# A change to a kernel

A Trainium2 kernel in raw Bass. Each change is traced through the code before it is run; then its result is given, and at the end why.

## The inputs

From the reference program:

~~~python
kernel_name = 'mk_sandwich_d1_jaxref_r8_e312d3'
~~~

The reference program's inputs, by name, type and shape:

~~~text
L0_attn_x: float32 [16, 256, 128]
L0_attn_W_qkv: float32 [128, 384]
L0_attn_b_qkv: float32 [384]
L0_attn_W_out: float32 [128, 128]
L0_attn_b_out: float32 [128]
L0_ffn_Wfc_s: float32 [128, 512]
L0_ffn_bfc_s: float32 [512]
L0_ffn_Wproj_s: float32 [512, 128]
L0_ffn_bproj_s: float32 [128]
L0_ffn_Wr: float32 [128, 8]
L0_ffn_Wfc: float32 [8, 128, 512]
L0_ffn_bfc: float32 [8, 512]
L0_ffn_Wproj: float32 [8, 512, 128]
L0_ffn_bproj: float32 [8, 128]
~~~

## The kernel

This version passes the check below. Parts that the changes do not touch are left out, as marked.

~~~python
import struct
from contextlib import ExitStack
import concourse.bass as bass
from concourse import mybir
ALU = mybir.AluOpType
ACT = mybir.ActivationFunctionType
F32 = mybir.dt.float32
BF16 = mybir.dt.bfloat16
F32R = mybir.dt.float32r
I32 = mybir.dt.int32
U32 = mybir.dt.uint32
AX_X = mybir.AxisListType.X
P = 128
D = 128
H, E = 16, 8
L = 256
TILES = 4
STEP = TILES * P
HID = 512
CH = HID // P
NE = 8
BLK = 256
FEAT_EPS = 1e-4
# ... lines 24 to 26 left out
def bf16_parts(value):
    parts = []
    for _ in range(3):
        bits = struct.unpack("<I", struct.pack("<f", value))[0] & 0xFFFF0000
        parts.append(struct.unpack("<f", struct.pack("<I", bits))[0])
        value -= parts[-1]
    return parts
def sandwich_kernel(nc, x, w_qkv, b_qkv, w_out, b_out, wfc_s, bfc_s, wproj_s, bproj_s, wr, wfc, bfc, wproj,
# ... lines 35 to 38 left out
    NS = TOKENS // STEP
# ... lines 40 to 44 left out
    EARLY = -(-(2 * STEP * COUNTED - NE * (BLK - 1)) // BLK)
    LIST = TOKENS + BLK
    ROW = D + 1
    WROW = HID + CH * D + CH + D
    B1_AT = HID + CH * D
    B2_AT = B1_AT + CH
# ... lines 51 to 58 left out
    with ExitStack() as ctx:
        def sb(name, shape, dt=F32):
            return ctx.enter_context(nc.sbuf_tensor(name, shape, dt))
        def bank(name, shape, dt=F32):
            return ctx.enter_context(nc.psum_tensor(name, shape, dt))
        def sem(name):
            return ctx.enter_context(nc.semaphore(name))
        ident = sb("ident", [P, P])
        ones3 = sb("ones3", [P, P], BF16)
        head_ones = sb("head_ones", [P, H])
        before = sb("before", [P, P], BF16)
        ones_bf = sb("ones_bf", [P, P], BF16)
        iota8 = sb("iota8", [P, NE])
        list_base = sb("list_base", [P, NE])
        dest = sb("dest", [P, NS, 2, TILES], I32)
        neg_half = sb("neg_half", [P, NT // 2])
        ln_eps = sb("ln_eps", [P, TILES])
        minus_one = sb("minus_one", [P, TILES])
# ... lines 77 to 82 stand in the diff
        taken = [0]
        def early(*shape):
            size = 1
            for n in shape:
                size *= n
            part = shared[:, taken[0]:taken[0] + size]
            taken[0] += size
            if len(shape) == 2:
                return part.rearrange("p (a b) -> p a b", a=shape[0])
            if len(shape) == 3:
                return part.rearrange("p (a b c) -> p a b c", a=shape[0], b=shape[1])
            return part
# ... lines 95 to 101 left out
        w2s_sb = sb("w2s_sb", [P, CH, D])
        NBIAS = NE * CH + CH
# ... lines 104 to 109 left out
        bk_col, bv_col = bkv_col[:, 0:1], bkv_col[:, 1:2]
# ... lines 111 to 113 left out
        b12 = sb("b12", [P, NE, CH + D])
# ... lines 115 to 135 left out
        xn_t = early(STEP)
        e_qk = early(2, STEP)
        r_qk = early(2, STEP)
        q0 = early(STEP)
        KV = sb("KV", [P, E, STEP])
        vr = sb("vr", [P, E, STEP])
        KC = early(STEP)
        pden = early(STEP)
        rden = sb("rden", [P, TILES, H])
        rden8 = early(TILES, E, H)
        qn = early(STEP)
        Z = sb("Z", [P, E, STEP])
# ... lines 148 to 150 left out
        xt2 = sb("xt2", [P, STEP])
        hs = sb("hs", [P, CH, STEP])
# ... lines 153 to 199 left out
        bT = bank("bT", [P, STEP])
        bA = bank("bA", [P, STEP])
        bB = bank("bB", [P, STEP])
        bV = [bank(f"bV{n}", [P, STEP]) for n in range(2)]
        bO = bank("bO", [P, STEP])
        bS = bank("bS", [P, STEP])
        bH = bank("bH", [P, STEP])
        bK = bV[0]
        ps_den, ps_keep = bB[:, 0:TILES * H], bS[:].bitcast(BF16)
        def ps_lg(i):
            return (bS if isinstance(i, int) and i >= NS else bB)[:, 64:64 + TILES * NE]
        def ps_rank(i):
            return (bS if isinstance(i, int) and i >= NS else bH)[:, 128:128 + TILES * NE]
        blk_t = [bT[:, 0:BLK], bH[:, 0:BLK]]
        blk_h = [[bV[0], bV[1]], [bA, bB]]
        blk_y = [bO, bS]
        half_bank = [blk_y[(NB - 2) % 2], blk_y[(NB - 1) % 2]]
        def y_bank(b, m):
# ... lines 218 to 223 stand in the diff
            consts setup_pe setup_dve setup_act ln0_late k_first k_eps
            ln0_mv ln0_st ve0_ready pow0_done ln0_rstd xn_first keep_ready xn_ready t0_done xnt_ready q_mm k_mm v_mm q_read k_read v_ready qk_ready
            kv_prod kc_ready kv_sum p_ready den_done den_inv rden_ready exp_done qn_ready z0_ready z_ready z1_ready out_done
            ln1_st ln1_mv ve1_ready ve2_ready pow1_done pow2_done ln1_rstd attn_ready x1_ready sq_done ln2_rstd
            xn2_ready rows_ready t2_done xt2_ready
            fc_done w1s_hi w1s_lo xt2_rest xt2_lo gelu_done sh_done sh_read
            lg_done lg_read top_ready idx_ready hot_ready hot_both chosen_ready rank_done pair_red acc_red acc_ready
            place_ready placed_ready pos_ready scattered scattered_late
            pads_ready spare_in cnt_done cnt_read tab table_ready ends_ready tails_in
            blk_tp blk_xhi blk_whi blk_wlo blk_tr blk_fc blk_gelu blk_mm2 blk_yr
            half_mm2 half_yr diag_ready
            gate_exp gate_w fin_zero fin_sh fin_sum fin_st fin_mv fin_ve fin_pow fin_shift fin_n fin_done out_stored""".split()
# ... lines 236 to 270 left out
        def from_on(b, first):
            return not isinstance(b, int) or b >= first
        def store(sp, g):
            sp.wait_ge(s["fin_done"], g + 1)
            sp.dma_start(out_rows[g * STEP:(g + 1) * STEP, :].rearrange("(t p) d -> p t d", p=P),
                         SH[:, TILES * g:TILES * (g + 1)]).then_inc(s["out_stored"], 16)
        @block.sync
        def _(sp):
# ... lines 279 to 281 left out
            n = NE * CH
            sp.dma_start(bias_rows[0:n, :], bfc.rearrange("e (c p) -> (e c) p", p=P)).then_inc(s["bias_in"], 16)
            sp.dma_start(bias_rows[n:n + CH, :], bfc_s.rearrange("(c p) -> c p", p=P)).then_inc(s["bias_in"], 16)
            sp.dma_start(X[:, TILES:2 * TILES, :], xt(TILES, 2 * TILES)).then_inc(s["x_second"], 16)
            sp.wait_ge(s["consts"], 1)
            for k, src in enumerate((b_out, bproj_s)):
                sp.dma_start(bias_raw[0:96:32, k],
                             src.rearrange("(o d) -> o d", o=1).broadcast_to([3, D])).then_inc(s["rows_in"], 16)
# ... lines 290 to 294 left out
            def rotate(st):
                sp.wait_ge(s["v_ready"], st + 1)
                for d in range(1, E):
                    m = d * H
                    sp.dma_start(vr[0:P - m, d], vr[m:P, 0]).then_inc(vr_in[d // 2], 16)
                    sp.dma_start(vr[P - m:P, d], vr[0:m, 0]).then_inc(vr_in[d // 2], 16)
            def pack(e):
                sp.dma_start(packed[e, :, 0:HID], wfc[e]).then_inc(s["packed_w"], 16)
                sp.dma_start(packed[e, :, HID:B1_AT].rearrange("p (c n) -> p c n", c=CH),
                             wproj[e].rearrange("(c p) n -> p c n", p=P)).then_inc(s["packed_w"], 16)
            rotate(0)
            sp.dma_start(b12[:, :, CH:CH + D], bproj.rearrange("(o e) d -> o e d", o=1).broadcast_to([P, NE, D])
# ... lines 307 to 335 left out
            def load_block(b, n, turn):
# ... lines 337 to 341 left out
                if from_on(b, NBUF):
# ... lines 343 to 357 left out
            for g in range(SPLIT):
                for j in range(TILES):
                    at = 2 * (g * STEP + j * P)
# ... lines 361 to 363 left out
            for g in range(SPLIT, NS):
                sp.dma_start(Y[g // PER_Y][:, g % PER_Y].rearrange("p t k d -> p t (k d)"),
                             results[2 * g * STEP:2 * (g + 1) * STEP, :]
# ... lines 367 to 375 left out
        @block.gpsimd
        def _(pool):
            g = nc.gpsimd
            g.memset(bias_raw[:], 0.0).then_inc(s["consts"], 1)
            g.memset(bias3[:], 0.0)
            g.memset(ones3[:], 0.0)
            g.memset(ident[:], 0.0)
            g.memset(before[:], 1.0)
            g.memset(ones_bf[:], 1.0)
            g.memset(keep[:], 1.0)
            g.memset(neg_half[:], -0.5)
            g.memset(ln_eps[:], LN_EPS)
# ... lines 388 to 393 stand in the diff
            g.memset(one8[:], 1.0).then_inc(s["consts"], 1)
            pool.wait_ge(s["consts"], 2)
            g.affine_select(out=ident[:], in_=ident[:], compare_op=ALU.not_equal, fill=1.0, base=0,
                            pattern=[[-1, P]], channel_multiplier=1)
            g.memset(keep[:].rearrange("p (s l) -> p s l", l=L)[:, :, 0:1], 0.0)
            g.affine_select(out=before[:], in_=before[:], compare_op=ALU.is_gt, fill=0.0, base=0,
                            pattern=[[1, P]], channel_multiplier=-1).then_inc(s["consts"], 1)
            def root0(a, b, count):
                g.tensor_tensor(rstd0[:, a:b], ve0[:, a:b], neg_half[:, 0:b - a], ALU.pow
                                ).then_inc(s["pow0_done"], 1)
                pool.wait_ge(s["pow0_done"], count)
                g.tensor_tensor(shift0[:, a:b], neg_mean0[:, a:b], rstd0[:, a:b], ALU.mult
# ... lines 406 to 457 left out
            g.iota(dest[:], [[2 * STEP, NS], [1, 2], [2 * P, TILES]], base=0, channel_multiplier=2)
            g.iota(steps16[:], [[0, NE], [BLK, LIST // BLK - 1]], base=0, channel_multiplier=0,
                   allow_small_or_imprecise_dtypes=True)
            g.iota(bnum[:], [[1, NB], [0, NE]], base=0, channel_multiplier=0, allow_small_or_imprecise_dtypes=True)
            g.iota(b256[:], [[BLK, NB]], base=0, channel_multiplier=0,
                   allow_small_or_imprecise_dtypes=True).then_inc(s["consts"], 1)
            pool.wait_ge(s["rows_in"], 32)
            parts = [0]
            def bias_part_done(ins):
                parts[0] += 1
                ins.then_inc(s["bias_parts"], 1)
                pool.wait_ge(s["bias_parts"], parts[0])
            bias_part_done(g.tensor_copy(bias_f, bias_raw[:]))
            for n in range(3):
# ... lines 472 to 477 stand in the diff
                    bias_part_done(g.tensor_tensor(bias_f, bias_f, bias_part[n][:], ALU.subtract))
            def fill_pads():
                for k in range(0, PADS, 3):
                    ins = g.memset(pads[:, k:k + 3], 0.0)
                ins.then_inc(s["pads_ready"], 1)
                pool.wait_ge(s["pads_ready"], 1)
                g.iota(pads[:].bitcast(I32)[:, :, :, D:ROW], [[BLK, PADS], [P, 2], [0, 1]], base=PAIRS,
                       channel_multiplier=1).then_inc(s["pads_ready"], 1)
            def scatters(i, first, last):
                if first == 0:
                    pool.wait_ge(s["pos_ready"], i - 1)
# ... lines 489 to 500 left out
            def route_chosen(i):
                pool.wait_ge(s["hot_ready"], i - 1)
                if from_on(i, 3):
# ... lines 504 to 511 left out
            def route_placed(i):
                pool.wait_ge(s["place_ready"], i - 1)
                if from_on(i, 3):
                    pool.wait_ge(s["pos_ready"], i - 2)
                g.tensor_tensor(placed[:], onehot[:], place[:].unsqueeze(1).broadcast_to([P, 2, TILES, NE]),
# ... lines 517 to 520 left out
            def iteration(i, head, tail, nxt, routed):
                if tail:
# ... lines 523 to 527 left out
                if nxt and routed:
                    route_gaps(i)
                    route_chosen(i)
                if tail:
# ... lines 532 to 535 left out
                if nxt and routed:
# ... lines 537 to 539 left out
                if tail and not nxt:
                    inv_std2(i)
                if nxt:
                    pool.wait_ge(s["kv_sum"], 4 * i + 1)
                    pool.wait_ge(s["qn_ready"], i + 1)
                    if from_on(i, 1):
# ... lines 546 to 548 left out
                if nxt and routed:
                    route_placed(i)
                if tail and nxt:
# ... lines 552 to 554 left out
                if routed:
# ... lines 556 to 586 left out
        def _(act):
# ... lines 588 to 594 left out
            a.activation(neg_ident[:], ident[:], ACT.Copy, scale=-1.0)
            def normal(which, dst, src, ready, count, total=None):
                act.wait_ge(s[f"ln{which}_rstd"], count)
                alone(act)
                for j in range(TILES):
                    ins = a.activation(dst(j), src(j), ACT.Identity, bias=shift[:, which, j:j + 1],
                                       scale=rstd[:, which, j:j + 1],
                                       accum_out=None if total is None else total[:, j:j + 1])
# ... lines 603 to 606 left out
            def ln0_apply(st):
                act.wait_ge(s["ln0_rstd"], 3 if from_on(st, 4) else 2)
                act.wait_ge(s["t0_done"], st)
                alone(act)
                for j in range(TILES):
                    ins = a.activation(xn[:, j], Xt(st, j), ACT.Identity, bias=col(shift0, st, j),
                                       scale=col(rstd0, st, j))
                ins.then_inc(s["xn_ready"], 1)
            def ln0_first():
                act.wait_ge(s["ln0_rstd"], 1)
                for j in range(TILES):
                    a.activation(xn[:, j], Xt(0, j), ACT.Identity, bias=col(shift0, 0, j),
                                 scale=col(rstd0, 0, j)).then_inc(s["xn_first"], 1)
            def late_sums():
                act.wait_ge(x_in[1], 16)
                for j in range(NT // 2, NT):
                    ins = a.activation(SH[:, j], X[:, j], ACT.Identity,
                                       accum_out=sum0[:, j - NT // 2:j - NT // 2 + 1])
                ins.then_inc(s["ln0_late"], 1)
            def late_squares():
                act.wait_ge(s["ln0_late"], 2)
                for j in range(NT // 2, NT):
                    ins = a.activation(SH[:, j], X[:, j], ACT.Square, bias=neg_mean0[:, j:j + 1],
                                       accum_out=sq0[:, j - NT // 2:j - NT // 2 + 1])
                ins.then_inc(s["ln0_late"], 1)
            def squares_of_x1(i):
                act.wait_ge(s["x1_ready"], i)
                alone(act)
                for j in range(TILES):
                    ins = a.activation(attn[:, j], Xt(i - 1, j), ACT.Square, scale=float(D),
                                       bias=neg_sum2[:, j:j + 1], accum_out=sq2[:, j:j + 1])
                ins.then_inc(s["sq_done"], 1)
            def rows_to_project(st, again):
                act.wait_ge(s["t0_done"], st + 1)
                if again:
                    act.wait_ge(s["v_mm"], st)
                a.activation(xn_t[:], bT[:], ACT.Copy).then_inc(s["xnt_ready"], 1)
            def qk_maps(st, again):
                act.wait_ge(s["q_mm"], st + 1)
                if again:
                    act.wait_ge(s["qk_ready"], 2 * st)
# ... lines 648 to 653 stand in the diff
            def v_rows(st, again):
# ... lines 655 to 664 stand in the diff
                a.activation(e_qk[:, 0], bA[:], ACT.Exp, bias=bq_scaled[:], scale=E ** -0.5)
                a.activation(r_qk[:, 0], bA[:], ACT.Relu, bias=bq_scaled[:],
                             scale=E ** -0.5).then_inc(s["q_read"], 1)
                v_rows(0, False)
                act.wait_ge(s["k_mm"], 1)
                a.activation(e_qk[:, 1], bB[:], ACT.Exp, bias=bk_col).then_inc(s["k_first"], 1)
                a.activation(r_qk[:, 1], bB[:], ACT.Relu, bias=bk_col).then_inc(s["k_read"], 1)
            def setup_weights():
                act.wait_ge(s["setup_pe"], 3)
                for half, bank in enumerate((bO, bV[1])):
                    ins = a.activation(wout_rot[:, 4 * half:4 * half + 4],
                                       bank[:].rearrange("p (a d) -> p a d", a=4), ACT.Copy)
                ins.then_inc(s["setup_act"], 1)
                act.wait_ge(s["w_rest"], 48)
                a.activation(w1s_hi[:], w1s_sb[:], ACT.Copy).then_inc(s["w1s_hi"], 1)
            act.wait_ge(s["w_first"], 32)
            for m in range(3):
                ins = a.activation(wqkv_sb[:, m], wqkv_raw[:, m * D:(m + 1) * D].rearrange("p (h e) -> p e h", h=H),
                                   ACT.Copy)
            ins.then_inc(s["setup_act"], 1)
# ... lines 685 to 688 left out
            def gelus(st, first, last, banks=(bH,) * CH):
                for c in range(first, last):
                    act.wait_ge(s["fc_done"], CH * st + c + 1)
                    a.activation(hs[:, c], banks[c][:], ACT.Gelu_apprx_tanh,
                                 bias=bias_cols[:, NE * CH + c:NE * CH + c + 1]).then_inc(s["gelu_done"], 1)
            def shared_out(st):
                act.wait_ge(s["sh_done"], st + 1)
                a.activation(SH[:, bass.ds(TILES * st, TILES), :], bA[:].rearrange("p (t d) -> p t d", t=TILES),
                             ACT.Copy).then_inc(s["sh_read"], 1)
            def rows_of(i):
                act.wait_ge(s["xn2_ready"], i - 1)
                if from_on(i, 3) and not second_set(i):
                    act.wait_ge(s["scattered"], 16 * 2 * TILES * (min(i - 2, COUNTED) if isinstance(i, int) else i - 2))
                rows = rows_of_step[second_set(i)]
                for k in range(2):
                    a.activation(rows[:, k, :, 0:D], xn2[:], ACT.Copy)
                dst = dest[:, i - 2] if isinstance(i, int) else \
                    dest[:, bass.ds(i - 2, 1)].rearrange("p o k t -> p (o k) t")
                a.activation(rows[:].bitcast(I32)[:, :, :, D:ROW].rearrange("p k t o -> p k (t o)"), dst, ACT.Copy
                             ).then_inc(s["rows_ready"], 1)
            def rest_of_x(i):
                if from_on(i, 3):
                    act.wait_ge(s["fc_done"], CH * (i - 2))
                act.wait_ge(s["xt2_rest"], i - 1)
                a.activation(xt2_lo[:], bT[:], ACT.Copy).then_inc(s["xt2_lo"], 1)
            def attention_out(i):
                if from_on(i, 2):
                    act.wait_ge(s["sq_done"], i - 1)
                normal(1, lambda j: attn[:, j], lambda j: bO[:, j * D:(j + 1) * D], "attn_ready", i, attn_sum)
            def second_norm(i):
                if from_on(i, 2):
                    act.wait_ge(s["t2_done"], i - 1)
                    act.wait_ge(s["rows_ready"], i - 1)
                normal(2, lambda j: xn2[:, j], lambda j: Xt(i - 1, j), "xn2_ready", i)
            def second_input(i, bank=bT):
                act.wait_ge(s["t2_done"], i)
                a.activation(xt2[:], bank[:], ACT.Copy).then_inc(s["xt2_ready"], 1)
            def iteration(i, head, tail, nxt, routed):
                if not head:
                    rest_of_x(i)
                    rows_of(i)
                    gelus(i - 2, 0, CH, spread_h)
# ... lines 731 to 746 stand in the diff
                if from_on(i, 1):
                    act.wait_ge(s["exp_done"], i)
                a.activation(rden8[:], rden[:].unsqueeze(2).broadcast_to([P, TILES, E, H]), ACT.Copy
                             ).then_inc(s["rden_ready"], 1)
# ... lines 751 to 757 stand in the diff
                    squares_of_x1(i)
                if isinstance(i, int) and i == 0:
                    setup_weights()
                if routed:
                    shared_out(i - 2)
# ... lines 763 to 770 stand in the diff
                    second_norm(i)
                    act.wait_ge(s["t2_done"], i)
                    if from_on(i, 2):
                        act.wait_ge(s["fc_done"], CH * (i - 1))
                    a.activation(xt2_hi[:], bT[:], ACT.Copy)
                    second_input(i)
            all_iterations(act, iteration)
            def step(b, n, turn):
                at = b if isinstance(b, int) else -1
                if at == 0:
                    attention_out(NS)
                if not isinstance(b, int) or b < NB:
                    act.wait_ge(wb_in[n], 16 * turn(0) + 16)
                    if from_on(b, 2):
                        act.wait_ge(s["blk_fc"], b - 1)
                    a.activation(w_hi[n % 2][:], wb[n][:, 0:HID], ACT.Copy).then_inc(s["blk_whi"], 1)
# ... lines 787 to 791 left out
                if from_on(b, 1):
                    m = (n - 1) % NBUF
                    act.wait_ge(s["blk_fc"], b)
                    if from_on(b, 3):
                        act.wait_ge(s["blk_mm2"], b - 2)
                    for c in range(CH):
                        ins = a.activation(hb[m % 2][:, c],
                                           blk_h[m % 2][c // 2][:, (c % 2) * BLK:(c % 2 + 1) * BLK],
                                           ACT.Gelu_apprx_tanh, bias=wb[m][:, B1_AT + c:B1_AT + c + 1])
# ... lines 801 to 810 left out
            def shared_in(g):
                act.wait_ge(s["fin_zero"], CLEAR_ORDER.index(g) + 1)
                a.activation(fin_bank[g][:], SH[:, TILES * g:TILES * (g + 1)].rearrange("p t d -> p (t d)"),
                             ACT.Copy).then_inc(s["fin_sh"], 1)
            for c in range(CH):
                gelus(NS - 1, c, c + 1, late_h)
                shared_in(CLEAR_ORDER[c])
            for g in CLEAR_ORDER[CH:]:
                shared_in(g)
            for n in range(NS):
                m = n % 3
                act.wait_ge(s["fin_shift"], n + 1)
                for j in range(TILES):
                    ins = a.activation(SH[:, TILES * n + j], fin_bank[n][:, j * D:(j + 1) * D], ACT.Identity,
                                       bias=shift[:, m, j:j + 1], scale=rstd[:, m, j:j + 1])
# ... lines 826 to 828 left out
        def _(pe):
            t = nc.tensor
            def warm_up(n, bank=bH):
                for _ in range(n):
                    t.matmul(bank[:].rearrange("p (t d) -> p t d", t=TILES), zeros[:],
                             zeros[:].unsqueeze(1).broadcast_to([P, TILES, D]), start=True, stop=True)
            pe.wait_ge(s["consts"], 2)
            warm_up(6)
            pe.wait_ge(s["consts"], 3)
            pe.wait_ge(s["bias_in"], 48)
            pe.wait_ge(s["setup_dve"], 1)
            t.transpose(bS[:, 0:NBIAS], bias_rows[:], ident[0:NBIAS, 0:NBIAS])
            t.transpose(bS[:, 64:67], bqkv_rows[:].rearrange("r e h -> r (e h)"), ident[0:3, 0:3]
# ... lines 842 to 848 stand in the diff
                                   is_transpose=True, skip_group_check=True)
                ins.then_inc(s[done], 1)
            def add_bias(bank, which):
                t.matmul(bank[:].rearrange("p (t d) -> p t d", t=TILES), ones3[:],
                         bias3[:, which].unsqueeze(1).broadcast_to([P, TILES, D]), start=True, stop=False,
                         skip_group_check=True)
            def ln0_transposes(st):
                pe.wait_ge(s["xn_ready"], st)
                if from_on(st, 3):
                    pe.wait_ge(s["xt2_lo"], st - 2)
                transposes(xn, "t0_done")
            def project(st, again):
                pe.wait_ge(s["xnt_ready"], st + 1)
                if from_on(st, 3):
                    pe.wait_ge(s["sh_read"], st - 2)
                t.matmul(bA[:], w3[:, 0:D], xn_t[:], start=True, stop=True).then_inc(s["q_mm"], 1)
                if not again:
                    t.matmul(bH[:], w3[:, 2 * D:3 * D], xn_t[:], start=True, stop=True).then_inc(s["v_mm"], 1)
                if again:
# ... lines 868 to 875 stand in the diff
                ins = t.matmul(bT[:, j * P:(j + 1) * P], xn[:, j], ident[:], start=(j == 0), stop=True,
                               is_transpose=True, skip_group_check=True)
            ins.then_inc(s["t0_done"], 1)
            pe.wait_ge(s["setup_act"], 1)
            project(0, False)
            pe.wait_ge(s["setup_dve"], 3)
            w2t = wout_t[:].rearrange("p a e h -> p (a e h)")
            for d in range(E):
# ... lines 884 to 893 stand in the diff
                t.matmul(bank[:], lo, xt2_hi[:], start=False, stop=True).then_inc(s["fc_done"], 1)
            def proj(st, c):
                pe.wait_ge(s["gelu_done"], CH * st + c + 1)
                for j in range(TILES):
                    ins = t.matmul(bA[:, j * D:(j + 1) * D], hs[:, c, j * P:(j + 1) * P], w2s_sb[:, c],
# ... lines 899 to 905 stand in the diff
            def out_part(st, part):
                if part:
                    pe.wait_ge(s["z_ready"], 3 * st + part)
                else:
                    pe.wait_ge(s["z0_ready"], st + 1)
                if part == 1 and not (isinstance(st, int) and st == NS - 1):
                    pe.wait_ge(s["z1_ready"], st + 1)
                for d in ((0,), (1, 2, 3), (4, 5), (6, 7))[part]:
                    for j in range(TILES):
                        ins = t.matmul(bO[:, j * D:(j + 1) * D], Z[:, d, j * P:(j + 1) * P], wout_rot[:, d],
                                       start=False, stop=True, skip_group_check=True)
                if part == 3:
                    ins.then_inc(s["out_done"], 1)
            def logits(i):
                if isinstance(i, int) and i == NS:
                    pe.wait_ge(s["kv_sum"], 4 * NS)
                elif isinstance(i, int) and i > NS:
                    pe.wait_ge(s["acc_ready"], i - 2)
                else:
                    pe.wait_ge(s["k_read"], i + 1)
                for j in range(TILES):
                    ins = t.matmul(ps_lg(i)[:, j * NE:(j + 1) * NE], xt2[:, j * P:(j + 1) * P], wr_sb[:],
                                   start=True, stop=True)
                ins.then_inc(s["lg_done"], 1)
            def ranks(i):
                pe.wait_ge(s["chosen_ready"], i - 1)
                rk = ps_rank(i).rearrange("p (t e) -> p t e", t=TILES)
                t.matmul(ps_rank(i), before[:], chosen[:].rearrange("p t e -> p (t e)"), start=True,
                         stop=False, skip_group_check=True)
                for j in range(TILES - 1):
                    n = TILES - 1 - j
                    t.matmul(rk[:, j + 1:, :], ones_bf[:],
                             chosen[:, j, :].unsqueeze(1).broadcast_to([P, n, NE]), start=False, stop=False,
                             skip_group_check=True)
                t.matmul(rk, ones_bf[:], chosen_acc[:].unsqueeze(1).broadcast_to([P, TILES, NE]), start=False,
                         stop=True, skip_group_check=True).then_inc(s["rank_done"], 1)
            def rest_of_x(i):
                pe.wait_ge(s["xt2_ready"], i)
                t.matmul(bT[:], neg_ident[:], xt2_hi[:], start=False, stop=True, skip_group_check=True
                         ).then_inc(s["xt2_rest"], 1)
            def iteration(i, head, tail, nxt, routed):
                again = from_on(i, 1)
                ga = from_on(i, 3)
                if isinstance(i, int) and i == 2:
                    pe.wait_ge(s["w1s_lo"], 1)
                if not head:
                    pe.wait_ge(s["xt2_ready"], i - 1)
                    logits(i)
                    proj_bias(i - 2)
                    pe.wait_ge(s["xt2_lo"], i - 1)
                    pe.wait_ge(s["kv_prod"], E // 2 * NS)
                    pe.wait_ge(s["qn_ready"], NS)
                    pe.wait_ge(s["place_ready"], i - 2)
                    pe.wait_ge(s["cnt_read"], 1)
                    for c in range(CH):
                        fc(i - 2, c, True, spread_h[c])
                    ranks(i)
                    for c in range(CH):
                        proj(i - 2, c)
# ... lines 965 to 977 stand in the diff
                    pe.wait_ge(s["p_ready"], i + 1)
                    if routed:
                        pe.wait_ge(s["lg_read"], i - 1)
                    t.matmul(ps_den, ones3[:], eps3[:].broadcast_to([P, TILES * H]), start=True, stop=False,
                             skip_group_check=True)
                    for j in range(TILES):
                        ins = t.matmul(ps_den[:, j * H:(j + 1) * H], pden[:, j * P:(j + 1) * P], head_ones[:],
# ... lines 985 to 995 stand in the diff
                        ins = t.transpose(bB[:, j * P:(j + 1) * P],
                                          rden8[:, j].rearrange("p e h -> p (e h)"), ident[:])
                    ins.then_inc(s["exp_done"], 1)
                if nxt:
# ... lines 1000 to 1006 stand in the diff
                    pe.wait_ge(s["attn_ready"], i)
                else:
# ... lines 1009 to 1014 stand in the diff
                    t.matmul(bB[:, 0:NE], ones_bf[:], chosen_acc[:], start=True, stop=True
                             ).then_inc(s["cnt_done"], 1)
                out_part(i, 0)
# ... lines 1018 to 1034 stand in the diff
                t.matmul(bS[:, 0:NE], ones_bf[:], chosen_acc[:], start=True, stop=False, skip_group_check=True)
                for j in range(TILES):
                    ins = t.matmul(bS[:, 0:NE], ones_bf[:], chosen[:, j, :], start=False, stop=True,
                                   skip_group_check=True)
                ins.then_inc(s["cnt_done"], 1)
            def rows_turned(b, n, turn):
                pe.wait_ge(xb_in[n], 16 * turn(0) + 16)
                if from_on(b, 2):
                    pe.wait_ge(s["blk_tr"], b - 1)
                for c in range(2):
                    ins = t.transpose(blk_t[n % 2][:, c * P:(c + 1) * P], xb[n][:, c, 0:D], ident[:])
                ins.then_inc(s["blk_tp"], 1)
            def first_layer(b, n, turn):
# ... lines 1048 to 1050 left out
                if from_on(b, 3):
# ... lines 1052 to 1055 left out
                for c in range(CH):
# ... lines 1057 to 1062 left out
            def second_layer(b, n):
                m = (n - 2) % NBUF
                pe.wait_ge(s["blk_gelu"], b - 1)
                if from_on(b, 4):
# ... lines 1067 to 1074 left out
                for r in range(2):
# ... lines 1076 to 1080 left out
                    for c in range(CH):
                        ins = t.matmul(bank_y[:, r * D:(r + 1) * D], hb[m % 2][:, c, r * P:(r + 1) * P],
                                       wb[m][:, HID + c * D:HID + (c + 1) * D],
                                       start=(c == 0 and (halves or r == 0)), stop=True, skip_group_check=True)
# ... lines 1085 to 1087 left out
            def step(b, n, turn):
# ... lines 1089 to 1099 left out
                if from_on(b, 1) and (not isinstance(b, int) or b - 1 < NB):
                    first_layer(b, n, turn)
                if at == 3:
                    pe.wait_ge(s["xt2_ready"], NS)
                    logits(NS + 1)
                if at == 4:
                    ranks(NS + 1)
                    total()
                if from_on(b, 2):
                    second_layer(b, n)
            over_blocks(pe, step, extra=2)
            def cleared(g):
                t.matmul(fin_bank[g][:].rearrange("p (t d) -> p t d", t=TILES), zeros[:],
                         zeros[:].unsqueeze(1).broadcast_to([P, TILES, D]), start=True, stop=False,
                         skip_group_check=True).then_inc(s["fin_zero"], 1)
            def routed_in(g):
# ... lines 1116 to 1119 left out
                for j in range(TILES):
                    if g < SPLIT:
                        pe.wait_ge(y_part[TILES * g + j], 16)
                    for k in range(2):
                        ins = t.matmul(fin_bank[g][:, j * D:(j + 1) * D], diag[:, TILES * g + j, k],
                                       Y[g // PER_Y][:, g % PER_Y, j, k], start=False, stop=True,
                                       skip_group_check=True)
# ... lines 1127 to 1129 left out
            for c in range(CH):
# ... lines 1131 to 1134 left out
            for c in range(CH):
                proj(NS - 1, c)
                cleared(CLEAR_ORDER[c + 1])
            for g in CLEAR_ORDER[CH + 1:]:
# ... lines 1139 to 1143 left out
        def _(dve):
# ... lines 1145 to 1181 left out
            v.tensor_copy(b12[:, :, 0:CH], bias_cols[:, 0:NE * CH].rearrange("p (e c) -> p e c", e=NE))
# ... lines 1183 to 1197 left out
            def prod(i, pair):
                if pair == 0 and from_on(i, 1):
                    dve.wait_ge(s["z1_ready"], i)
                dve.wait_ge(vr_in[pair], (64 if pair else 32) * (i + 1))
                v.tensor_tensor(KV[:, 2 * pair:2 * pair + 2], bK[:].unsqueeze(1).broadcast_to([P, 2, STEP]),
                                vr[:, 2 * pair:2 * pair + 2], ALU.mult).then_inc(s["kv_prod"], 1)
# ... lines 1204 to 1207 left out
            def zed(i, part):
# ... lines 1209 to 1214 left out
                v.tensor_tensor(Z[:, first:first + n], KV[:, first:first + n],
                                qn[:].unsqueeze(1).broadcast_to([P, n, STEP]), ALU.mult).then_inc(s["z_ready"], 1)
# ... lines 1217 to 1219 left out
            def route_top(i):
                dve.wait_ge(s["lg_read"], i - 1)
                if from_on(i, 3):
# ... lines 1223 to 1233 left out
            def route_hot(i):
                dve.wait_ge(s["top_ready"], 2 * TILES * (i - 1))
                v.tensor_tensor(onehot[:], topi[:, :, 0:2].rearrange("p t k -> p k t").unsqueeze(3)
                                .broadcast_to([P, 2, TILES, NE]),
                                iota8[:].unsqueeze(1).unsqueeze(1).broadcast_to([P, 2, TILES, NE]),
                                ALU.is_equal).then_inc(s["hot_ready"], 1)
            def route_chosen(i):
                dve.wait_ge(s["hot_ready"], i - 1)
                if from_on(i, 3):
# ... lines 1243 to 1248 left out
            def route_place(i):
                dve.wait_ge(s["rank_done"], i - 1)
                v.tensor_tensor(place[:], ps_rank(i).rearrange("p (t e) -> p t e", t=TILES),
                                list_base[:].unsqueeze(1).broadcast_to([P, TILES, NE]),
                                ALU.add).then_inc(s["place_ready"], 1)
            def route_placed(i):
# ... lines 1255 to 1259 left out
                v.tensor_tensor(placed[:], onehot[:], place[:].unsqueeze(1).broadcast_to([P, 2, TILES, NE]),
                                ALU.mult).then_inc(s["placed_ready"], 1)
            def route_pos(i):
                dve.wait_ge(s["placed_ready"], i - 1)
                if from_on(i, 3) and not second_set(i):
                    dve.wait_ge(s["scattered"], 16 * 2 * TILES * (min(i - 2, COUNTED) if isinstance(i, int) else i - 2))
                pos = pos_of_step[second_set(i)]
                with nc.allow_low_precision(reason="one term of each sum is a row number, the others are zero"):
# ... lines 1268 to 1282 left out
            def list_blocks(counts, compare):
                link(v.tensor_tensor(full16[:], counts.unsqueeze(2).broadcast_to([1, NE, M]), steps16[:], compare))
                link(v.tensor_reduce(nblk[:], full16[:], AX_X, ALU.add))
            def block_experts(first, last, ends_of):
                k = last - first
                link(v.tensor_tensor(past[:, 0:k], bnum[:, 0:k], ends_of.unsqueeze(1).broadcast_to([1, k, NE]),
# ... lines 1289 to 1291 left out
            def block_rows(first, last):
                k, at = last - first, tabf[:, NB + first:NB + last]
                link(v.tensor_tensor(pastj[:, 0:k], past[:, 0:k], jump[:].unsqueeze(1).broadcast_to([1, k, NE]),
# ... lines 1295 to 1325 left out
            def iteration(i, head, tail, nxt, routed):
                again = from_on(i, 1)
                alone_here = routed and not nxt
# ... lines 1329 to 1334 left out
                    sums_of(1, lambda j: bO[:, j * D:(j + 1) * D])
                    mean_var(1, i)
                    route(i)
                    return
                if head and not again:
                    dve.wait_ge(s["q_read"], 1)
                    v.scalar_tensor_tensor(out=q0[:], in0=e_qk[:, 0], scalar=1.0, in1=r_qk[:, 0],
                                           op0=ALU.min, op1=ALU.add).then_inc(s["qk_ready"], 1)
                    dve.wait_ge(s["k_first"], 1)
                    v.tensor_scalar(e_qk[:, 1], e_qk[:, 1], 1.0, FEAT_EPS, ALU.min, ALU.add
                                    ).then_inc(s["k_first"], 1)
                    dve.wait_ge(s["k_read"], 1)
# ... lines 1347 to 1358 stand in the diff
                    dve.wait_ge(s["kc_ready"], i + 1)
                    if again:
                        dve.wait_ge(s["den_done"], i)
                    v.scalar_tensor_tensor(out=pden[:], in0=q0[:], scalar=FEAT_EPS, in1=KC[:], op0=ALU.add,
                                           op1=ALU.mult).then_inc(s["p_ready"], 1)
                    prod(i, 0)
                    prod(i, 1)
                if tail:
                    dve.wait_ge(s["out_done"], i)
                    sums_of(1, lambda j: bO[:, j * D:(j + 1) * D])
                if alone_here:
                    logits_in(i)
                if tail:
                    mean_var(1, i)
                if routed:
# ... lines 1374 to 1379 left out
                if routed:
# ... lines 1381 to 1383 left out
                if head:
                    dve.wait_ge(s["den_done"], i + 1)
                    if again:
# ... lines 1387 to 1393 left out
                if head:
                    dve.wait_ge(s["exp_done"], i + 1)
                    v.scalar_tensor_tensor(out=qn[:], in0=q0[:], scalar=FEAT_EPS, in1=bB[:], op0=ALU.add,
                                           op1=ALU.mult).then_inc(s["qn_ready"], 1)
                    prod(i, 3)
                if routed:
# ... lines 1400 to 1402 left out
                if not nxt:
                    count(1)
                if head:
                    dve.wait_ge(s["qn_ready"], i + 1)
                    if again:
                        dve.wait_ge(s["out_done"], i)
                    if not nxt:
# ... lines 1410 to 1413 left out
                    if routed and nxt:
# ... lines 1415 to 1419 left out
                if not nxt:
# ... lines 1421 to 1437 left out
            def both_gates(n):
# ... lines 1439 to 1443 left out
                v.tensor_tensor(dst, ident[:].unsqueeze(1).broadcast_to([P, 2, P]), w.broadcast_to([P, 2, P]),
                                ALU.mult).then_inc(s["diag_ready"], 1)
            def step(b, n, turn):
                if not isinstance(b, int) or b < NB:
                    dve.wait_ge(s["blk_tp"], b + 1)
                    if from_on(b, 2):
# ... lines 1450 to 1466 left out
                if from_on(b, 2):
# ... lines 1468 to 1473 left out
                    if from_on(b, NBUF + 2):
# ... lines 1475 to 1482 left out
                    else:
                        v.tensor_tensor(yb[m][:], y_bank(b, m)[:, 0:2 * D].rearrange("p (r d) -> p r d", r=2),
                                        wb[m][:, B2_AT:WROW].unsqueeze(1).broadcast_to([P, 2, D]),
# ... lines 1486 to 1538 left out
~~~

## The check

Each version is built for the chip and then run in the instruction-level simulator with its race detector on. The run must end, and the outputs must be finite and agree with the reference within bounds. A version can fail by a data race, a semaphore race, a deadlock, NaN or inf, wrong values, a read of memory that it has not written, or a refusal by the build. The simulator fills memory that was never written with NaN and refuses most reads of bytes that still belong to an earlier tile.

## Change 1, to the kernel above

~~~diff
--- before.py
+++ after.py
@@ -77,6 +77,7 @@
         keep = sb("keep", [P, STEP], BF16)
         zeros = sb("zeros", [P, P], BF16)
         eps3 = sb("eps3", [P, 1], BF16)
+        feat3 = sb("feat3", [P, 1], BF16)
         neg_ident = sb("neg_ident", [P, P], F32R)
         shared = sb("shared", [P, NT * 2 * P])
         diag = shared[:].rearrange("p (n k d) -> p n k d", n=NT, k=2)
@@ -218,6 +219,7 @@
             return bO if isinstance(b, int) and b == 3 else blk_y[m % 2]
         late_h = [bH, bV[1], bV[0], bB]
         CLEAR_ORDER = [0, 6, 3, 2, 1, 4, 5]
+        pair_h = [bH, bV[1], bH, bV[1]]
         spread_h = [bH, bV[0], bV[1], bB]
         fin_bank = [bT, bB, bV[0], bV[1], bO, bS, bH, bA]
         names = """waited x_first x_second w_first w_rest bias_in rows_in b2_in bias_parts packed_w packed_b
@@ -388,6 +390,7 @@
             g.memset(minus_one[:], -1.0)
             g.memset(zeros[:], 0.0)
             g.memset(eps3[:], 0.0)
+            g.memset(feat3[:], 0.0)
             g.memset(chosen_acc[:], 0.0)
             g.memset(cum_done[:], 0.0)
             g.memset(done[:], 0.0)
@@ -472,6 +475,7 @@
                 row = slice(32 * n, 32 * n + 1)
                 bias_part_done(g.memset(ones3[row, :], 1.0))
                 bias_part_done(g.memset(eps3[row, :], bf16_parts(DEN_EPS)[n]))
+                bias_part_done(g.memset(feat3[row, :], bf16_parts(FEAT_EPS)[n]))
                 bias_part_done(g.tensor_copy(bias_part[n][:], bias_f))
                 bias_part_done(g.tensor_copy(bias3[row], bias_part[n][row]))
                 if n < 2:
@@ -648,6 +652,7 @@
                 a.activation(e_qk[:, 0], bA[:], ACT.Exp, bias=bq_scaled[:], scale=E ** -0.5)
                 a.activation(r_qk[:, 0], bA[:], ACT.Relu, bias=bq_scaled[:],
                              scale=E ** -0.5).then_inc(s["q_read"], 1)
+                v_rows(st, again)
                 act.wait_ge(s["k_mm"], st + 1)
                 a.activation(e_qk[:, 1], bB[:], ACT.Exp, bias=bk_col)
                 a.activation(r_qk[:, 1], bB[:], ACT.Relu, bias=bk_col).then_inc(s["k_read"], 1)
@@ -655,10 +660,7 @@
                 act.wait_ge(s["v_mm"], st + 1)
                 if again:
                     act.wait_ge(s["kv_prod"], E // 2 * st)
-                a.activation(vr[:, 0], (bA if again else bH)[:], ACT.Identity, bias=bv_col).then_inc(s["v_ready"], 1)
-            def k_plus_eps(st):
-                act.wait_ge(s["k_read"], st + 1)
-                a.activation(r_qk[:, 1], r_qk[:, 1], ACT.Copy, bias=FEAT_EPS).then_inc(s["k_eps"], 1)
+                a.activation(vr[:, 0], (bV[1] if again else bH)[:], ACT.Identity, bias=bv_col).then_inc(s["v_ready"], 1)
             def first_maps():
                 act.wait_ge(s["setup_dve"], 2)
                 act.wait_ge(s["q_mm"], 1)
@@ -731,16 +733,15 @@
                     return
                 if routed and nxt:
                     rest_of_x(i)
-                    gelus(i - 2, 0, 1)
                     act.wait_ge(s["lg_done"], i - 1)
                     if from_on(i, 3):
                         act.wait_ge(s["top_ready"], 2 * TILES * (i - 2))
                     a.activation(lg[:], ps_lg(i).rearrange("p (t e) -> p t e", t=TILES), ACT.Copy
                                  ).then_inc(s["lg_read"], 1)
-                    gelus(i - 2, 1, 3)
+                    gelus(i - 2, 0, 3, pair_h)
                 elif routed:
                     rest_of_x(i)
-                    gelus(i - 2, 0, 3)
+                    gelus(i - 2, 0, 3, pair_h)
                 if tail:
                     attention_out(i)
                 act.wait_ge(s["den_inv"], i + 1)
@@ -751,7 +752,7 @@
                 if nxt:
                     ln0_apply(i + 1)
                 if routed:
-                    gelus(i - 2, 3, 4)
+                    gelus(i - 2, 3, 4, pair_h)
                 if nxt:
                     rows_to_project(i + 1, True)
                 if tail:
@@ -763,8 +764,6 @@
                     rows_of(i)
                 if nxt:
                     qk_maps(i + 1, True)
-                    v_rows(i + 1, True)
-                    k_plus_eps(i + 1)
                 if isinstance(i, int) and i == 0:
                     late_squares()
                 if tail:
@@ -842,7 +841,8 @@
                         ).then_inc(s["setup_pe"], 1)
             pe.wait_ge(s["w_first"], 32)
             t.transpose(bO[:, 0:D], wout_sb[:], ident[:]).then_inc(s["setup_pe"], 1)
-            warm_up(3)
+            warm_up(2)
+            warm_up(1, bK)
             def transposes(src, done, bank=bT):
                 for j in range(TILES):
                     ins = t.matmul(bank[:, j * P:(j + 1) * P], src[:, j], ident[:], start=(j == 0), stop=True,
@@ -868,8 +868,11 @@
                     pe.wait_ge(s["qn_ready"], st)
                 t.matmul(bB[:], w3[:, D:2 * D], xn_t[:], start=True, stop=True).then_inc(s["k_mm"], 1)
                 if again:
-                    pe.wait_ge(s["q_read"], st + 1)
-                    t.matmul(bA[:], w3[:, 2 * D:3 * D], xn_t[:], start=True, stop=True).then_inc(s["v_mm"], 1)
+                    if from_on(st, 3):
+                        pe.wait_ge(s["gelu_done"], CH * (st - 2))
+                    if isinstance(st, int) and st == 1:
+                        pe.wait_ge(s["setup_act"], 2)
+                    t.matmul(bV[1][:], w3[:, 2 * D:3 * D], xn_t[:], start=True, stop=True).then_inc(s["v_mm"], 1)
             w3 = wqkv_sb[:].rearrange("p m e h -> p (m e h)")
             for j in range(TILES):
                 pe.wait_ge(s["xn_first"], j + 1)
@@ -884,10 +887,12 @@
                 dst = (bO, bV[1])[d // 4][:, (d % 4) * D:(d % 4 + 1) * D]
                 ins = t.transpose(dst, w2t[:, d * H:d * H + D], ident[:])
             ins.then_inc(s["setup_pe"], 1)
-            pe.wait_ge(s["bias_parts"], 15)
-            def fc(st, c, again, bank=bH):
-                if again or c >= 1:
-                    pe.wait_ge(s["gelu_done"], CH * st + (c if bank is bH else 0))
+            pe.wait_ge(s["bias_parts"], 18)
+            def fc(st, c, again, bank):
+                if bank is pair_h[c] and c >= 2:
+                    pe.wait_ge(s["gelu_done"], CH * st + c - 1)
+                elif again:
+                    pe.wait_ge(s["gelu_done"], CH * st)
                 hi, lo = [part[:, c * P:(c + 1) * P] for part in (w1s_hi, w1s_lo)]
                 t.matmul(bank[:], hi, xt2_lo[:], start=True, stop=False)
                 t.matmul(bank[:], hi, xt2_hi[:], start=False, stop=False)
@@ -899,7 +904,13 @@
                                    start=False, stop=True, skip_group_check=True)
                 if c == CH - 1:
                     ins.then_inc(s["sh_done"], 1)
+            def k_plus_eps(st):
+                pe.wait_ge(s["qk_ready"], 2 * st + 1)
+                t.matmul(bK[:], ones3[:], feat3[:].broadcast_to([P, STEP]), start=False, stop=True,
+                         skip_group_check=True).then_inc(s["k_eps"], 1)
             def proj_bias(st):
+                if isinstance(st, int) and st + 2 < NS or not isinstance(st, int):
+                    pe.wait_ge(s["q_read"], st + 3)
                 if from_on(st, 1):
                     pe.wait_ge(s["sh_read"], st)
                 add_bias(bA, 1)
@@ -965,13 +976,14 @@
                     return
                 if routed:
                     pe.wait_ge(s["xt2_ready"], i - 1)
+                    logits(i)
                     proj_bias(i - 2)
                     pe.wait_ge(s["xt2_lo"], i - 1)
                     if ga:
                         pe.wait_ge(s["place_ready"], i - 2)
-                    fc(i - 2, 0, ga)
-                    logits(i)
-                    fc(i - 2, 1, ga)
+                    fc(i - 2, 0, ga, pair_h[0])
+                    pe.wait_ge(s["v_ready"], i + 1)
+                    fc(i - 2, 1, ga, pair_h[1])
                     proj(i - 2, 0)
                 if head:
                     pe.wait_ge(s["k_read"], i + 1)
@@ -985,11 +997,12 @@
                                        start=False, stop=True, skip_group_check=True)
                     ins.then_inc(s["den_done"], 1)
                 if routed:
-                    fc(i - 2, 2, ga)
-                if routed:
+                    fc(i - 2, 2, ga, pair_h[2])
                     proj(i - 2, 1)
-                    fc(i - 2, 3, ga)
+                    fc(i - 2, 3, ga, pair_h[3])
                     proj(i - 2, 2)
+                    pe.wait_ge(s["gelu_done"], CH * (i - 2) + 3)
+                    ranks(i)
                 if head:
                     pe.wait_ge(s["rden_ready"], i + 1)
                     for j in range(TILES):
@@ -1000,7 +1013,6 @@
                     ln0_transposes(i + 1)
                 if routed:
                     proj(i - 2, 3)
-                    ranks(i)
                 if nxt:
                     project(i + 1, True)
                 if again:
@@ -1009,6 +1021,7 @@
                     pe.wait_ge(s["setup_act"], 2)
                 add_bias(bO, 0)
                 if not nxt:
+                    pe.wait_ge(s["gelu_done"], CH * (NS - 2))
                     warm_up(6, bV[1])
                     pe.wait_ge(s["acc_ready"], COUNTED)
                     pe.wait_ge(s["qn_ready"], NS)
@@ -1018,17 +1031,17 @@
                 if not nxt:
                     warm_up(8, bV[1])
                 out_part(i, 1)
+                if nxt:
+                    k_plus_eps(i + 1)
                 if tail:
                     if nxt:
                         pe.wait_ge(s["xnt_ready"], i + 2)
                     pe.wait_ge(s["xn2_ready"], i)
                     transposes(xn2, "t2_done")
                 out_part(i, 2)
-                if tail and not nxt:
+                if tail:
                     rest_of_x(i)
                 out_part(i, 3)
-                if tail and nxt:
-                    rest_of_x(i)
             pe.wait_ge(s["w_rest"], 48)
             all_iterations(pe, iteration)
             def total():
@@ -1347,12 +1360,14 @@
                     dve.wait_ge(s["k_first"], 2)
                     v.tensor_tensor(bK[:], e_qk[:, 1], r_qk[:, 1], ALU.add).then_inc(s["qk_ready"], 1)
                 elif head:
-                    dve.wait_ge(s["k_eps"], i)
+                    dve.wait_ge(s["k_read"], i + 1)
                     for half, dst in ((1, bK), (0, q0)):
                         v.scalar_tensor_tensor(out=dst[:], in0=e_qk[:, half], scalar=1.0, in1=r_qk[:, half],
                                                op0=ALU.min, op1=ALU.add).then_inc(s["qk_ready"], 1)
                 if head:
                     dve.wait_ge(s["qk_ready"], 2 * i + 2)
+                    if again:
+                        dve.wait_ge(s["k_eps"], i)
                     v.tensor_tensor_scan(KC[:], keep[:], bK[:], 0.0, ALU.mult,
                                          ALU.add).then_inc(s["kc_ready"], 1)
                 if head:
~~~

### Trace

1. The hunks, in order.
- New SBUF tile `feat3` [P,1] BF16.
- New list `pair_h = [bH, bV[1], bH, bV[1]]`.
- Pool memsets `feat3`, then writes its rows 0, 32 and 64 with three more `bias_part_done` increments.
- ACT `qk_maps` calls `v_rows` between the q and k maps. V is read from bV[1], and the ACT `k_plus_eps` goes.
- ACT gelus use `pair_h`, and gelu 0 moves behind the logits copy.
- The last of three PE warm-ups goes to bK (bV[0]).
- `project` sends V to bV[1] with new waits, and `bias_parts` 15 becomes 18.
- `fc` takes its bank as an argument, with new gelu waits.
- PE `k_plus_eps` accumulates into bK, and `proj_bias` waits on `q_read`.
- PE `logits`, `ranks` and `rest_of_x` move earlier.
- DVE waits on `k_read`, and later on `k_eps`.

2. Constants. The old `bias_parts` count is 1 + 3·4 + 2 = 15, and three more make 18, the value PE awaits. `feat3` is zero outside three rows, `ones3` is one in those rows, and the bf16 parts sum to FEAT_EPS. Contraction therefore gives FEAT_EPS at every output. Both operands are bf16 and the output is a 512-column fp32 bank, which is legal. The memset precedes the row writes on Pool with `consts` and later waits between. The tile adds two payload bytes per partition.

3. Does `start=False` into bK add, or overwrite K? By the Trainium skill's PSUM page, a matmul without the first flag adds where the written bit is set, and DVE writes leave bits alone. `warm_up(1, bK)` covers all 128 partitions and 512 columns and sets every bit. Setup transposes then go to bO and bV[1]. V at step 0 goes to bH, and `fc` in steady state uses bH and bV[1]. bV[0] next receives a start matmul through `spread_h` at i = NS, after the last `k_plus_eps(NS-1)`. The bits hold, so K + eps results.

4. Values of the handshake. DVE step 0 makes `qk_ready` 1 (q0) and 2 (bK), with eps folded into `e_qk`. At step 1 the loop writes bK first, giving 3, then q0, giving 4. `k_plus_eps(1)` waits 2·1+1 = 3, which is the bK write. The scan waits `qk_ready` 4 and `k_eps` 1. At step 5 the values are 11, 12 and 5. `k_eps` has exactly one increment per step from 1. The q0 instruction running beside the matmul touches only SBUF, so bV[0] has one user.

5. Can `k_plus_eps(i+1)` block PE for ever? It needs `k_read` i+2 through DVE. ACT issues that in `qk_maps(i+1)`, ahead of `second_norm(i)`, and it needs `k_mm`, already issued by `project(i+1)`. DVE must finish iteration i first. Its printed Z work needs `out_done` i, from the previous PE iteration, and Z parts do not wait on `out_part(i,2)` in what is printed. The `prod(i+1,0)` that needs `z1_ready` comes after the scan. No printed wait there depends on `t2_done` of this iteration.

6. V in bV[1]. For st=1, `setup_act` 2 means wout_rot has been copied out of bV[1]. ACT runs `setup_weights` before `qk_maps(1)`, so no cycle forms. For st=2 the previous V read must be complete: `project` waits `qn_ready` 2, behind DVE products that need `vr_in`, which needs `v_ready` 2. For st=3 it waits `gelu_done` 4, covering all four gelus of step 0. For general st=i+1, CH·(i-1) is exactly the total after `gelus(i-2,3,4)`. ACT issues that gelu before `rows_to_project(i+1)`, so the wait is reachable.

7. The `v_rows` write of vr[:,0] waits `kv_prod` 4·st. Its last product, `prod(i,3)`, follows `exp_done` i+1, issued by PE before `project(i+1)`. PE reaches `v_mm` without needing V to be read. This wait closes.

8. fc banks at i=2: c=0 writes bH, whose step-0 V read is long past. c=1 writes bV[1] after `v_ready` 3, the read of V(2). c=2 waits `gelu_done` 1 and reuses bH. c=3 waits 2 and reuses bV[1]. At i=7 these are 21 and 22. In `spread_h`, c=2 and c=3 differ from `pair_h`, so the `again` arm waits for all earlier gelus. The `late_h` matmuls depend on unprinted lines.

9. Bank bA. V no longer sits there, but q of step i does until read. `proj_bias(i-2)` waits `q_read` i+1, precisely that read. At i=NS no new q exists, and logits(NS) waits `kv_sum`. Next `project(st)` waits `sh_read` st-2 and follows proj 3.

10. Bank bB. `logits(i)` now comes first but keeps `k_read` i+1. The den matmul waits `lg_read` i-1 before restarting the bank, and ACT takes that copy before its gelus (at i=NS-1 DVE takes it, in `logits_in`), so fc 0 need not precede it.

11. `ranks(i)` in bH moves before the rden8 transposes. Gelu 2, the last reader of bH, is covered by `gelu_done` CH·(i-2)+3, and the next fc 0 waits `place_ready` i-2 when i≥3. A new cycle would arise if DVE's `route_hot` or its last-iteration `route_chosen` came after its `exp_done` wait. Those calls lie in left-out lines. Two routed groups stand before the `den_done` wait, and Pool's `route_chosen` stands before its `qn_ready` wait, which is compatible with progress but does not prove it. `route_place`, waiting `rank_done`, only gets its rank sooner.

12. `rest_of_x(i)` before `out_part(i,3)` waits `xt2_ready` i. ACT reaches it through `t2_done` i and `fc_done` CH·(i-1), both issued before by PE, and nothing there needs `out_done` i+1. It writes bT, not bO. The last warm-ups in bV[1] gained `gelu_done` CH·(NS-2), the full count of step NS-3.

13. Weighing. The riskiest new access is the accumulation onto DVE-written bK. It is closed by the bit-setting `warm_up(1, bK)` and by the `qk_ready` 2·st+1 and `k_eps` waits. The remaining doubt is the unseen position of the routing calls relative to `exp_done`, a possible deadlock with no printed line supporting it. The forecast is that the version passes.

Verdict before the run: it passes the check (chance of passing: 76 in 100).

### Result

The version passed the check. It also gave the right result on a Trainium2 chip.

## Why change 1 passed

A near version failed with a data race:

~~~text
PsumBankConflict: PSUM bank conflict (core 0): PE WRITE(bV1) and the earlier Activation READ(bV1) both use PSUM bank 4, partitions 0-31, and nothing orders them: the earlier instruction is Activation instruction #42 and engine PE is only synchronized with Activation instructions through #40.
Prior Instruction I-1920 : ACT Activation out=[dt.float32@wout_rot_set+512:[[1024, 128], [1, 512]]] in=[dt.float32@bV1_set:[[512, 128], [1, 512]], 0, 1, 0] func=ActivationFunctionType.Copy  update:S[setup_act]++1
[cut]
~~~

From that version to this one:

~~~diff
--- before.py
+++ after.py
@@ -842,5 +842,6 @@
             pe.wait_ge(s["w_first"], 32)
             t.transpose(bO[:, 0:D], wout_sb[:], ident[:]).then_inc(s["setup_pe"], 1)
-            warm_up(3)
+            warm_up(2)
+            warm_up(1, bK)
             def transposes(src, done, bank=bT):
                 for j in range(TILES):
@@ -870,4 +871,6 @@
                     if from_on(st, 3):
                         pe.wait_ge(s["gelu_done"], CH * (st - 2))
+                    if isinstance(st, int) and st == 1:
+                        pe.wait_ge(s["setup_act"], 2)
                     t.matmul(bV[1][:], w3[:, 2 * D:3 * D], xn_t[:], start=True, stop=True).then_inc(s["v_mm"], 1)
             w3 = wqkv_sb[:].rearrange("p m e h -> p (m e h)")
~~~

The change moves the V projection from `bA` to `bV[1]`. At setup that bank holds transposed output weights, which ACT copies out in `setup_weights`: `bO` first, then `bV[1]`, and the second copy alone raises `setup_act` to 2.

PE reaches `project(1, True)` within iteration 0. Its older `pe.wait_ge(s["setup_act"], 2)` stands later, before `add_bias(bO, 0)`, so it cannot cover a V matmul issued earlier. Before this change V went to `bA`, and that late wait was enough.

The line that holds is the wait under `if isinstance(st, int) and st == 1:`, directly ahead of the matmul into `bV[1][:]`. The near version lacks it. Its message names PE WRITE(bV1) against Activation instruction #42, I-1920, the copy into `wout_rot` that updates `setup_act`, with PE synchronized only through #40. The PE instruction is not identified by number; likely it is the V matmul of step 1.

The wait cannot block for ever: ACT issues `setup_weights` before `qk_maps(1)`.

The deciding rule, two engines on one PSUM bank and quadrant must be ordered, comes from the message and the Trainium skill's PSUM page. From st = 3 on, `gelu_done` at CH·(st-2) guards the same bank.

The trace in hindsight. The forecast was right. Step 6 decided it: it names `setup_act` 2 as the order between the copy of `bV[1]` and V of step 1, which is exactly the pair behind the near message. Recounted and agreeing: 15 and 18 parts, 3 for the K write at step 1, 11, 12 and 5 at step 5, 21 and 22 at i = 7.

Step 13 ranked the accumulation onto `bK` above this place; the near message shows the bank handover failing, and no run shown isolates the written bits. Steps 5, 8 and 11 rested partly on left-out lines. The pass settles that the earlier `ranks(i)` and `k_plus_eps` make no deadlock for the tested shape.

To carry over. When a matmul's output moves to another PSUM bank, list that bank's setup-time readers too, and check that a wait on their completion stands before the first new write, not merely later in the same iteration.
